# A change to a kernel

A Trainium2 kernel in raw Bass for eight cores. Each change is traced through the code before it is run; then its result is given, and at the end why.

## The inputs

From the reference program:

~~~python
kernel_name = 'mk_adj_ffn_d1_adj_r2_69e2d6'
~~~

The reference program's inputs, by name, type and shape, before any split over the cores:

~~~text
x: float32 [8, 1024, 256]
adj: int32 [8, 1024, 1024]
L0_gnn_attn_w: float32 [3, 512]
L0_gnn_attn_b: float32 [3]
L0_gnn_W1: float32 [3, 256, 1024]
L0_gnn_b1: float32 [3, 1024]
L0_gnn_W2: float32 [3, 1024, 256]
L0_gnn_b2: float32 [3, 256]
L0_gnn_g1: float32 [3, 256]
L0_gnn_beta1: float32 [3, 256]
L0_gnn_g2: float32 [3, 256]
L0_gnn_beta2: float32 [3, 256]
L0_ffn_ln_g: float32 [256]
L0_ffn_ln_b: float32 [256]
L0_ffn_attn_w: float32 [256, 256]
L0_ffn_attn_b: float32 [256]
L0_ffn_gate_w: float32 [8, 256]
L0_ffn_fc1_w: float32 [8, 1024, 256]
L0_ffn_fc1_b: float32 [8, 1024]
L0_ffn_fc2_w: float32 [8, 256, 1024]
L0_ffn_fc2_b: float32 [8, 256]
L0_ffn_next_w: float32 [256, 256]
L0_ffn_next_b: float32 [256]
~~~

## The kernel

This version passes the check below. Parts that the changes do not touch are left out, as marked.

~~~python
from contextlib import ExitStack
import concourse.bass as bass
from concourse import mybir
P = 128
F32 = mybir.dt.float32
BF16 = mybir.dt.bfloat16
F16 = mybir.dt.float16
I32 = mybir.dt.int32
ALU = mybir.AluOpType
ACT = mybir.ActivationFunctionType
CORES = 8
EPS = 1e-5
SLOPE = 0.2
NOT_NBR = 2.0 ** 100
LEAST = -(2.0 ** 120)
W_SCALE, IN_SCALE = 2.0 ** 8, 2.0 ** 4
def adj_ffn_kernel(nc, x, adj, attn_rows, attn_b, w1, w2, bias1, b2_rows, rows, norm_cols, ffn_cols, out_cols,
                   attn_w, next_w, eye, out):
    N, D = x.shape
    NT = N // P
    L = attn_rows.shape[0]
    KD = D // P
    STAGES = w1.shape[0]
    HID = w1.shape[2]
    KH = HID // P
    UR = 4
    U = UR * P
    HALVES = NT // UR
    GNN = L * HALVES
    W_SLOTS = 3
    HID_BANKS = 4
    W_CHUNK, W_BUFS = 1024, 4
    W1_CHUNKS = KD * HID // W_CHUNK
    CHUNKS = 2 * W1_CHUNKS
    assert HALVES == 2 and STAGES == L + HALVES and N == NT * P
    with ExitStack() as ctx:
        def sb(name, shape, dt=F32):
            return ctx.enter_context(nc.sbuf_tensor(name, shape, dt))
        def sem(name):
            return ctx.enter_context(nc.semaphore(name))
        X = sb("X", [P, NT, D + 1])
# ... lines 42 to 75 left out
        G = sb("G", [P, NT])
        H = sb("H", [P, NT])
        near_G = sb("near_G", [P, UR])
        near_H = sb("near_H", [P, UR])
        G_drop = sb("G_drop", [P, UR])
        near_sum = sb("near_sum", [P, UR, D + 1])
        factor = sb("factor", [P, UR])
        rden = sb("rden", [P, NT])
        NORMS = 4
        stats = sb("stats", [P, NORMS, NT, 6])
        mv = sb("mv", [P, NORMS, NT, 2])
        var_e = sb("var_e", [P, NORMS, NT])
        rstd = sb("rstd", [P, NORMS, NT])
        shift = sb("shift", [P, NORMS, NT])
        neg_half = sb("neg_half", [P, NT])
        eps_row = sb("eps_row", [P, NT])
        act_tick = sb("act_tick", [P, 1])
        zero_row = sb("zero_row", [P, NT])
        rise_row = sb("rise_row", [P, NT])
        far_col = sb("far_col", [P, 1])
        tick_in = sb("tick_in", [P, 1])
        ones = sb("ones", [1, P])
        first_row = sb("first_row", [1, 2 * D])
        prob_words = prob[:, :, :, :].rearrange("p a t u -> p (a t u)")
        adj_in = prob_words.bitcast(I32).rearrange("p (t n) -> p t n", t=NT)
# ... lines 101 to 104 left out
        H_row = hT_rest
        x_raw = h
        b2_rows_in = near_sum[:, 0:L, 0:D]
        x_in, z2 = nbr_words[:, 0], nbr_words[:, 1]
        nbr_t_words = nbr_t[:, :, :].rearrange("p t n -> p (t n)").bitcast(F32).rearrange("p (s d u) -> p s d u", d=KD, u=U)
        oT, yT = nbr_t_words[:, 0:2], nbr_t_words[:, 2]
        agg = [ctx.enter_context(nc.psum_tensor(f"agg{i}", [P, 512], F32)) for i in range(UR)]
        ff = [ctx.enter_context(nc.psum_tensor(f"ff{i}", [P, 512], F32)) for i in range(2)]
        work = [ctx.enter_context(nc.psum_tensor(f"work{i}", [P, 512], F32)) for i in range(2)]
# ... lines 114 to 119 left out
        def hid_bank(u, k):
            if u < GNN:
                return ((work[0], work[1], agg[2], agg[3]), (work[0], agg[0], agg[1], work[1]))[u % HALVES][k % HID_BANKS]
            return ((work[0], work[1], agg[2], agg[3]), (work[0], work[1], agg[0], agg[1]))[u - GNN][k % HID_BANKS]
        def nbr_bank(it):
            return (agg[0], agg[1], agg[3], agg[0])[it] if it < UR else work[0]
        x_loaded = [sem(f"x_loaded{i}") for i in range(HALVES)]
        adj_loaded = [sem(f"adj_loaded{i}") for i in range(NT)]
# ... lines 128 to 130 left out
        first_row_spread = sem("first_row_spread")
        attn_row_ready = sem("attn_row_ready")
        rows_in = sem("rows_in")
        later_rows_in = sem("later_rows_in")
        consts_in = sem("consts_in")
        chunk_in = [sem(f"chunk_in{i}") for i in range(W_BUFS)]
        xin_loaded = sem("xin_loaded")
        stored = sem("stored")
        ident_ready = sem("ident_ready")
        norm_consts = sem("norm_consts")
        ones_set = sem("ones_set")
        far_set = sem("far_set")
        cols_scaled = sem("cols_scaled")
        nbr_made = sem("nbr_made")
        nbr_ready = sem("nbr_ready")
        nbrt_done = sem("nbrt_done")
        nbrt_ready = sem("nbrt_ready")
        var_ready = [sem(f"var_ready{i}") for i in range(NORMS + 1)]
        rstd_ready = [sem(f"rstd_ready{i}") for i in range(NORMS + 1)]
        shift_ready = [sem(f"shift_ready{i}") for i in range(NORMS + 1)]
        START = NORMS
        xn_ready = [sem(f"xn_ready{i}") for i in range(HALVES)]
        s_ready = sem("s_ready")
        s_done = sem("s_done")
# ... lines 155 to 199 left out
        out_ready = sem("out_ready")
        table_loaded = sem("table_loaded")
        dve_step = sem("dve_step")
        pool_step = sem("pool_step")
        assert L == 3
        block = ctx.enter_context(nc.Block())
        def splits(l):
            return ((0, CHUNKS + W1_CHUNKS), (CHUNKS + W1_CHUNKS, 3 * CHUNKS), (3 * CHUNKS, 4 * CHUNKS),
                    (4 * CHUNKS, STAGES * CHUNKS))[l]
        DVE_MASKS = [((0,) if l == 0 else (UR,), (2, 4, 7) if l == 0 else (3,))[half] for l in range(L) for half in range(HALVES)]
        def masks_before(u, t, by_dve):
            by = lambda v, n: sum((i in DVE_MASKS[v]) == by_dve for i in range(n))
            return sum(by(v, NT) for v in range(u)) + by(u, t + 1)
        OUT_COLS = (((0, U),), ((0, U // 2), (U // 2, U)))
        y_bank = (ff, work)
        next_bank = ((agg[2], agg[3]), (agg[0], agg[1]))
        def half_rows(tensor, half):
            return tensor[half * U:(half + 1) * U, :].rearrange("(p q) d -> p q d", q=UR)
        def tile_cols(row, t):
            half, q = divmod(t, UR)
            return row[:, half * U:(half + 1) * U].rearrange("p (x q) -> p q x", q=UR)[:, q]
        @block.sync
        def _(sp):
            def load_chunk(c):
                s, i = divmod(c, CHUNKS)
                if c >= W_BUFS:
                    sp.wait_ge(w_split, c - W_BUFS + 1)
                if i < W1_CHUNKS:
                    k = W_CHUNK // HID
                    src = w1[s].rearrange("(k p) n -> p k n", p=P)[:, i * k:(i + 1) * k]
                else:
                    k = W_CHUNK // D
                    src = w2[s].rearrange("(k p) n -> p k n", p=P)[:, (i - W1_CHUNKS) * k:(i - W1_CHUNKS + 1) * k]
                sp.dma_start(chunk[:, c % W_BUFS].rearrange("p (k n) -> p k n", k=k), src).then_inc(chunk_in[c % W_BUFS], 16)
            sp.dma_start(x_raw[:, 0:UR], half_rows(x, 0)).then_inc(x_loaded[0], 16)
            sp.dma_start(x_raw[:, UR:NT], half_rows(x, 1)).then_inc(x_loaded[1], 16)
            for t in range(NT):
                half, q = divmod(t, UR)
# ... lines 238 to 261 left out
        def _(pool):
            steps = [0]
            def step(ins):
                steps[0] += 1
                ins.then_inc(pool_step, 1)
                pool.wait_ge(pool_step, steps[0])
            def power(kind, a, b, count):
                which = kind % NORMS
                pool.wait_ge(var_ready[kind], count)
                step(pool.tensor_tensor(var_e[:, which, a:b], mv[:, which, a:b, 1], eps_row[:, a:b], ALU.add))
                pool.tensor_tensor(rstd[:, which, a:b], var_e[:, which, a:b], neg_half[:, a:b], ALU.pow)\
                    .then_inc(rstd_ready[kind], 1)
            def own_edge(it):
                pool.wait_ge(nbr_made, it + 1)
                own = tile_cols(nbr[:, it], it)
                pool.tensor_tensor(own, own, off_diag[:], ALU.mult).then_inc(nbr_ready, 1)
            def mask(u, t):
                l, half = divmod(u, HALVES)
                if t in DVE_MASKS[u]:
                    return
                if l == 0:
                    pool.wait_ge(nbrt_ready, (half + 1) * UR)
                pool.wait_ge(t_ready, u * NT + t + 1)
                pool.tensor_tensor(prob[:, 1 - half, t], prob[:, 1 - half, t], nbr_t[:, t, half * U:(half + 1) * U], ALU.subtract)\
                    .then_inc(masked, 1)
            def add_b2(u, r):
                l, half = divmod(u, HALVES)
                t = half * UR + r
                pool.wait_ge(turn_done, (u + 1) * KD)
                step(pool.tensor_tensor(h[:, t], h[:, t], row_s[:, l, 0], ALU.mult))
                pool.tensor_tensor(h[:, t], h[:, t], row_s[:, l, 1], ALU.add).then_inc(eb_ready, 1)
            def affine(u, r):
                l, half = divmod(u, HALVES)
                t = half * UR + r
                pool.wait_ge(z_ready, u * UR + r + 1)
                step(pool.tensor_tensor(X[:, t, 0:D], h[:, t], row_s[:, l, 2], ALU.mult))
                pool.tensor_tensor(X[:, t, 0:D], X[:, t, 0:D], row_s[:, l, 3] if l < L - 1 else x_in[:, t], ALU.add)\
                    .then_inc(x_ready, 1)
            pool.memset(neg_half[:], -0.5).then_inc(norm_consts, 1)
            pool.memset(eps_row[:], EPS).then_inc(norm_consts, 1)
            pool.wait_ge(norm_consts, 2)
            power(START, 0, UR, 1)
            pool.wait_ge(ident_in, 16)
            pool.tensor_copy(ident16[:], ident[:]).then_inc(ident_ready, 1)
            step(pool.tensor_scalar(off_diag[:], ident[:], -1.0, 1.0, ALU.mult, ALU.add))
            power(START, UR, NT, 2)
            for it in range(UR):
                own_edge(it)
            pool.wait_ge(rstd_ready[START], HALVES)
            for t in range(NT):
                pool.tensor_scalar(X[:, t, 0:D], x_raw[:, t], mv[:, 0, t, 0:1], rstd[:, 0, t:t + 1], ALU.subtract, ALU.mult)\
                    .then_inc(xn_ready[t // UR], 1)
                if t in (UR - 1, UR + 2, NT - 1):
                    own_edge((UR, UR + 1, UR + 2)[(UR - 1, UR + 2, NT - 1).index(t)])
            for l in range(L):
                A, B = HALVES * l, HALVES * l + 1
                for t in range(UR if l else 0, NT):
                    mask(A, t)
                    if l == 0 and t == 1:
                        own_edge(UR + 3)
                for t in range(NT):
                    mask(B, t)
                for r in range(UR):
                    power(0, r, r + 1, A * UR + r + 1)
                for r in range(UR):
                    power(0, UR + r, UR + r + 1, B * UR + r + 1)
                    if l == L - 1 and r % 2:
                        pool.wait_ge(xin_loaded, HALVES * 16)
                        for t in range(UR + 2) if r == 1 else range(UR + 2, NT):
                            step(pool.tensor_tensor(x_in[:, t], x_in[:, t], row_s[:, l, 3], ALU.add))
                if l == 0:
                    pool.wait_ge(rows_in, 2 * 16)
                    for i in range(L):
                        step(pool.tensor_tensor(row_s[:, i, 1], row_s[:, i, 1], b2_rows_in[:, i], ALU.add))
                for r in range(UR):
                    add_b2(A, r)
                for r in range(UR):
                    add_b2(B, r)
                for half in range(HALVES):
                    u, t0 = HALVES * l + half, half * UR
                    if l < L - 1 and half:
                        for do, r in ((power, 0), (mask, 0), (power, 1), (affine, 0), (power, 2), (mask, 1), (power, 3), (mask, 2),
                                      (affine, 1), (affine, 2), (mask, 3), (affine, 3)):
                            if do is power:
                                power(1, t0 + r, t0 + r + 1, u * UR + r + 1)
                            else:
                                do(u if do is affine else u + 1, r)
                    elif half == 0:
                        for r in range(UR + 1):
                            if r < UR:
                                power(1, t0 + r, t0 + r + 1, u * UR + r + 1)
                            if r:
                                affine(u, r - 1)
                            if l == L - 1 and r == UR - 1:
                                power(2, 0, 1, 1)
# ... lines 357 to 366 left out
        def _(dve):
# ... lines 368 to 370 left out
            def step(ins):
                steps[0] += 1
                ins.then_inc(dve_step, 1)
                return steps[0]
            def need(n):
                dve.wait_ge(dve_step, n)
            def reduce(in0, in1, op0, op1, start, accum):
                junks[0] += 1
                slot = junks[0] % 2
                if junk_steps[slot]:
                    need(junk_steps[slot])
                n = in0.shape[-1]
                junk_steps[slot] = step(dve.tensor_tensor_reduce(junk[:, slot, 0:n], in0, in1, 1.0, start, op0, op1, accum))
                return junk_steps[slot]
            def ask_rstd(kind, t, src, done=True):
                which = kind % NORMS
                need(step(dve.bn_stats(stats[:, which, t], src)))
                ins = dve.bn_aggr(mv[:, which, t], stats[:, which, t])
                if done:
                    ins.then_inc(var_ready[kind], 1)
            def make_shift(kind, a, b):
                which = kind % NORMS
                dve.scalar_tensor_tensor(shift[:, which, a:b], mv[:, which, a:b, 0], -1.0, rstd[:, which, a:b], ALU.mult, ALU.mult)\
                    .then_inc(shift_ready[kind], 1)
            def columns(l, half):
                a, b = half * UR, (half + 1) * UR
                dve.wait_ge(s_ready, l * NT + b)
                step(dve.scalar_tensor_tensor(s8[:, a:b], s_ij[:, a:b, 1], 1.0 - SLOPE, zero_row[:, a:b], ALU.mult, ALU.add))
                step(dve.scalar_tensor_tensor(s2[:, a:b], s_ij[:, a:b, 1], SLOPE, zero_row[:, a:b], ALU.mult, ALU.add))
                dve.scalar_tensor_tensor(c8[:, a:b], s_ij[:, a:b, 0], attn_bias[:, l:l + 1], rise_row[:, a:b], ALU.add, ALU.mult)\
                    .then_inc(cols_ready, 1)
# ... lines 402 to 416 left out
            LATE_ROWS = (range(UR, NT), range(UR + 2, NT), range(UR + 2, NT))
            def make_guard(a, b, um, g, h, done):
                c = c8[:, a:b]
                need(steps[0])
                step(dve.scalar_tensor_tensor(g_part[:, a:b], um, -SLOPE, c, ALU.mult, ALU.add))
                need(step(dve.scalar_tensor_tensor(h_part[:, a:b], um, -1.0, c, ALU.mult, ALU.subtract)))
                step(dve.scalar_tensor_tensor(g, um, -1.0, g_part[:, a:b], ALU.mult, ALU.min))
                dve.scalar_tensor_tensor(h, um, -SLOPE, h_part[:, a:b], ALU.mult, ALU.min).then_inc(done, 1)
            def guard(u):
                a, b = u % HALVES * UR, (u % HALVES + 1) * UR
                dve.wait_ge(cols_ready, u + 1)
                make_guard(a, b, u_half[:, 1, a:b], G[:, a:b], H[:, a:b], guard_ready)
                if u >= HALVES and u % HALVES == 0:
                    need(steps[0])
                    dve.tensor_tensor(G_drop[:], G[:, a:b], near_G[:], ALU.subtract).then_inc(drop_ready, 1)
            def guard_near(l):
                dve.wait_ge(cols_ready, l * HALVES + 1)
                make_guard(0, UR, u_half[:, 0, 0:UR], near_G[:], near_H[:], near_guard)
            def scores(u, t):
                l, half = divmod(u, HALVES)
                bank = g_bank[half]
                if l and half == 0 and t < UR:
                    bank = near_g_bank
                    if t == 0:
                        dve.wait_ge(near_bcast, l)
                        dve.wait_ge(near_h_copied, l)
                        dve.wait_ge(cols_ready, l * HALVES + 1)
                elif t == (UR if l and half == 0 else 0):
                    dve.wait_ge(bcast_done, u + 1)
                    dve.wait_ge(h_copied, u + 1)
                    dve.wait_ge(cols_ready, (l + 1) * HALVES if u else 1)
                if u == 0 and t == UR:
                    dve.wait_ge(cols_ready, HALVES)
                dve.scalar_tensor_tensor(prob[:, 1 - half, t], bank[:, 0:U], s8[:, t:t + 1], H_row[:, half], ALU.add, ALU.max)\
                    .then_inc(t_ready, 1)
                if t in DVE_MASKS[u]:
                    if u < HALVES:
                        dve.wait_ge(nbrt_ready, (half + 1) * UR)
                    dve.wait_ge(t_ready, u * NT + t + 1)
                    dve.tensor_tensor(prob[:, 1 - half, t], prob[:, 1 - half, t], nbr_t[:, t, half * U:(half + 1) * U], ALU.subtract)\
                        .then_inc(dve_masked, 1)
            def first_sums(u, rows):
# ... lines 459 to 474 left out
                for r in rows:
                    need(done[r])
                    dve.scalar_tensor_tensor(h[:, tile[r]], sums[r][:, 0:D], rden[:, tile[r]:tile[r] + 1], X[:, tile[r], 0:D],
                                             ALU.mult, ALU.add).then_inc(agg_moved, 1)
                for r in rows:
                    dve.wait_ge(agg_moved, u * UR + r + 1)
                    done[r] = step(dve.bn_stats(stats[:, 0, tile[r]], h[:, tile[r]]))
                for r in rows:
                    need(done[r])
                    dve.bn_aggr(mv[:, 0, tile[r]], stats[:, 0, tile[r]]).then_inc(var_ready[0], 1)
            def first_shift(u, r):
                dve.wait_ge(rstd_ready[0], u * UR + r + 1)
                t = u % HALVES * UR + r
                make_shift(0, t, t + 1)
            def turned_low(u, d):
                l, half = divmod(u, HALVES)
                dve.wait_ge(hT_high, u * KD + d + 1)
                dve.tensor_tensor(inT[:, half, 1, d], turn_bank[half][d][:, 0:U], inT[:, half, 0, d], ALU.subtract).then_inc(hT_low, 1)
            def hidden_low(u, k):
                dve.wait_ge(hid_high, u * KH + k + 1)
                dve.tensor_tensor(hid[:, k, 1], hid_bank(u, k)[:, 0:U], hid[:, k, 0], ALU.subtract).then_inc(hid_low, 1)
            def split_low(c):
                s, i = divmod(c, CHUNKS)
                w, i = divmod(i, W1_CHUNKS)
                a, b = i * W_CHUNK, (i + 1) * W_CHUNK
                high, low = [(w1s, w2s)[w][:, s % W_SLOTS, j].rearrange("p k n -> p (k n)")[:, a:b] for j in range(2)]
                dve.wait_ge(w_high, c + 1)
                dve.scalar_tensor_tensor(low, chunk[:, c % W_BUFS], W_SCALE, high, ALU.mult, ALU.subtract).then_inc(w_split, 1)
            def second_sum(u, r):
                l, half = divmod(u, HALVES)
                t = half * UR + r
                n = u * UR + r + 1
                dve.wait_ge(sums_done, n)
                dve.wait_ge(eb_ready, n)
                dve.scalar_tensor_tensor(h[:, t], ff[r % 2][:, 0:D], 1.0 / W_SCALE, h[:, t], ALU.mult, ALU.add)\
                    .then_inc(ff_moved, 1)
            def second_stats(u, r):
# ... lines 512 to 517 left out
                need(n)
                dve.bn_aggr(mv[:, 1, t], stats[:, 1, t]).then_inc(var_ready[1], 1)
                if l + 1 < L:
                    reduce(h[:, t], attn_row[:, l + 1, 0], ALU.mult, ALU.add, 0.0, s_raw[:, t, 0:1])
                    need(steps[0])
                    step(dve.scalar_tensor_tensor(s_mid[:, t], neg_sum[:, l + 1], mv[:, 1, t, 0:1], s_raw[:, t], ALU.mult, ALU.add))
            def second_shift(u, r):
                l, half = divmod(u, HALVES)
                t = half * UR + r
                if l + 1 < L:
                    need(steps[0])
                dve.wait_ge(rstd_ready[1], u * UR + r + 1)
                if l + 1 < L:
                    dve.scalar_tensor_tensor(s_ij[:, t], s_mid[:, t], rstd[:, 1, t:t + 1], zero_row[:, 0:2], ALU.mult, ALU.add)\
                        .then_inc(s_ready, 1)
                make_shift(1, t, t + 1)
            def front_stats(f, r):
                dve.wait_ge(x_ready, (GNN - HALVES + f) * UR + r + 1)
                ask_rstd(2, f * UR + r, X[:, f * UR + r, 0:D])
            def front_first(f, r):
                t = f * UR + r
                dve.wait_ge(rstd_ready[2], t + 1)
                dve.tensor_scalar(h[:, t], X[:, t, 0:D], mv[:, 2, t, 0:1], rstd[:, 2, t:t + 1], ALU.subtract, ALU.mult)\
                    .then_inc(n1_ready, 1)
                dve.wait_ge(n1_ready, t + 1)
                ask_rstd(3, t, h[:, t])
            def front_shift(f, r):
                t = f * UR + r
                dve.wait_ge(rstd_ready[3], t + 1)
                make_shift(3, t, t + 1)
            def front_second(f, r):
                t = f * UR + r
                dve.wait_ge(rstd_ready[3], t + 1)
                dve.tensor_scalar(z2[:, t], h[:, t], mv[:, 3, t, 0:1], rstd[:, 3, t:t + 1], ALU.subtract, ALU.mult)\
                    .then_inc(front_ready, 1)
            def attention_out(f):
                for d in range(KD):
                    dve.wait_ge(attn_done, f * KD + d + 1)
                    dve.wait_ge(front_moved, f * 3 * KD + d + 1)
                    n = step(dve.scalar_tensor_tensor(xfT[:, d], work[d][:, 0:U], ffn_col[:, 2, d:d + 1], xfT[:, d],
                                                      ALU.add, ALU.add))
                    need(n)
                    need(step(dve.tensor_scalar(inT[:, f, 0, d], xfT[:, d], IN_SCALE, None, ALU.mult)))
                    dve.scalar_tensor_tensor(inT[:, f, 1, d], xfT[:, d], IN_SCALE, inT[:, f, 0, d], ALU.mult, ALU.subtract)\
                        .then_inc(xa_split, 1)
            def output(f):
                dve.wait_ge(front_moved, (f + 1) * 3 * KD)
                for i, (a, b) in enumerate(OUT_COLS[f]):
                    for n in range(KD):
                        dve.wait_ge(o_gelu, (f + i) * KD + n + 1)
                        dve.tensor_tensor(oT[:, f, n, a:b], oT[:, f, n, a:b], x1T[:, f, n, a:b], ALU.add).then_inc(out_ready, 1)
            def score_rows(part):
                if part == 0:
                    dve.wait_ge(rows_in, 2 * 16)
                    dve.wait_ge(later_rows_in, 16)
                    for i in range(1, L):
                        for w in range(2):
                            reduce(row_s[:, i - 1, 3], attn_row[:, i, w], ALU.mult, ALU.add, 0.0, k_dot[:, i, w:w + 1])
                    need(steps[0])
                    step(dve.tensor_tensor(attn_bias[:, 1:L], attn_bias[:, 1:L], k_dot[:, 1:L, 0], ALU.add))
                if part == 1:
                    for i in range(1, L):
                        for w in range(2):
                            step(dve.tensor_tensor(attn_row[:, i, w], attn_row[:, i, w], row_s[:, i - 1, 2], ALU.mult))
                if part == 2:
                    need(steps[0])
                    step(dve.tensor_reduce(neg_sum[:, 1:L], attn_row[:, 1:L], mybir.AxisListType.X, ALU.add))
                if part == 3:
                    need(steps[0])
                    step(dve.tensor_tensor(attn_bias[:, 1:L], attn_bias[:, 1:L], k_dot[:, 1:L, 1], ALU.add))
                    need(step(dve.tensor_scalar(neg_sum[:, 1:L], neg_sum[:, 1:L], -1.0, None, ALU.mult)))
            def start_dots(w, a, b):
                for t in range(a, b):
                    reduce(x_raw[:, t], attn_row[:, 0, w], ALU.mult, ALU.add, 0.0, s_raw[:, t, w:w + 1])
            def start_scores(w, a, b):
                need(steps[0])
                need(step(dve.scalar_tensor_tensor(s_mid[:, a:b, w], mv[:, 0, a:b, 0], neg_sum[:, 0, w:w + 1], s_raw[:, a:b, w],
                                                   ALU.mult, ALU.subtract)))
                dve.wait_ge(rstd_ready[START], HALVES)
                return dve.scalar_tensor_tensor(s_ij[:, a:b, w], s_mid[:, a:b, w], -1.0, rstd[:, 0, a:b], ALU.mult, ALU.mult)
            dve.memset(ones[:], 1.0).then_inc(ones_set, 1)
            dve.memset(X[:, :, D:D + 1], 1.0).then_inc(ones_set, 1)
            step(dve.memset(zero_row[:], 0.0))
            step(dve.memset(rise_row[:], 1.0 - SLOPE))
            dve.memset(tick_in[:], 0.0).then_inc(far_set, 1)
            dve.memset(far_col[:], NOT_NBR).then_inc(far_set, 1)
            for half in range(HALVES):
                tiles = range(half * UR, (half + 1) * UR)
                dve.wait_ge(x_loaded[half], 16)
                for t in tiles:
                    step(dve.bn_stats(stats[:, 0, t], x_raw[:, t]))
                need(steps[0])
                for t in tiles:
                    ins = dve.bn_aggr(mv[:, 0, t], stats[:, 0, t])
                ins.then_inc(var_ready[START], 1)
                if half == 0:
                    dve.wait_ge(attn_row_ready, 1)
                    step(dve.tensor_reduce(neg_sum[:, 0:1], attn_row[:, 0:1], mybir.AxisListType.X, ALU.add))
                start_dots(1, half * UR, (half + 1) * UR)
            start_scores(1, 0, NT).then_inc(s_ready, NT)
            start_dots(0, 0, UR)
            need(step(start_scores(0, 0, UR)))
            dve.wait_ge(bias_in, 16)
            columns(0, 0)
            for l in range(L):
                A, B = HALVES * l, HALVES * l + 1
                chunks = iter(range(*splits(l)))
                if l == 0:
                    for it in range(0, UR, 2):
                        for half in range(HALVES):
# ... lines 628 to 654 left out
                    for it in late:
                        row_max(l, 0, it)
                        if it == late[0]:
                            scores(A, UR + 2)
                        row_max(l, 1, it)
                    guard(B)
                    scores(A, UR + 3)
                for t in range(NT):
                    scores(B, t)
                if l == 0:
                    dve.wait_ge(consts_in, 6 * 16)
                    dve.tensor_scalar(norm_col[:], norm_col[:], IN_SCALE, None, ALU.mult).then_inc(cols_scaled, 1)
                first_sums(A, (0, 1))
                first_sums(A, (2, 3))
                for r in range(UR):
                    first_shift(A, r)
                if l == 0:
                    split_low(next(chunks))
                    split_low(next(chunks))
                first_sums(B, (0, 1))
                if 0 < l < L - 1:
                    split_low(next(chunks))
                first_shift(B, 0)
                first_shift(B, 1)
                for d in range(KD):
                    turned_low(A, d)
                first_sums(B, (2, 3))
                first_shift(B, 2)
                first_shift(B, 3)
                for k in range(KH):
                    hidden_low(A, k)
                    if l == 0 and k in (0, 1) or l and 2 <= k < (5, 6)[l - 1]:
                        split_low(next(chunks))
                    elif l == 0 and k in (2, 3):
                        score_rows(k)
                turned_low(B, 0)
                for r in range(UR):
                    second_sum(A, r)
                    if r:
                        second_shift(A, r - 1)
                    second_stats(A, r)
                    if r == 1:
                        turned_low(B, 1)
                    if l < 2 and r == 1:
                        split_low(next(chunks))
                second_shift(A, UR - 1)
                if l + 1 < L:
# ... lines 702 to 762 left out
        def _(act):
            tables = [0]
            def table(function):
                if tables[0]:
                    act.wait_ge(table_loaded, tables[0])
                act.activation(act_tick[:], tick_in[:], function).then_inc(table_loaded, 1)
                tables[0] += 1
            def normalise(kind, count, dst, src, t, done):
                which = kind % NORMS
                act.wait_ge(shift_ready[kind], count)
                act.activation(dst, src, ACT.Identity, scale=rstd[:, which, t:t + 1], bias=shift[:, which, t:t + 1])\
                    .then_inc(done, 1)
            def neighbours(it):
                act.wait_ge(adj_loaded[it], 16)
                act.activation(nbr[:, it], adj_in[:, (it + UR) % NT], ACT.Relu, scale=-NOT_NBR, bias=far_col[:, 0:1]).then_inc(nbr_made, 1)
            def neighbours_turned(it):
                act.wait_ge(nbrt_done, it + 1)
                src = nbr_bank(it)[:, :].bitcast(BF16).rearrange("p (t n) -> p t n", n=P)
                act.activation(nbr_t[:, :, it * P:(it + 1) * P], src, ACT.Copy).then_inc(nbrt_ready, 1)
            def copy_s(l, half):
                if l == 0:
                    act.wait_ge(guard_ready, 1)
                else:
                    act.wait_ge(ff_moved, (l * HALVES - 1) * UR + 1)
                act.activation(first_s[:, half], s_bank[half][:, 0:U], ACT.Copy).then_inc(s_copied, 1)
            def copy_h(u):
                act.wait_ge(h_bcast, u + 1)
                if u >= HALVES and u % HALVES == 0:
                    act.wait_ge(t_ready, u * NT + UR)
                act.activation(H_row[:, u % HALVES], h_bank[:, 0:U], ACT.Copy).then_inc(h_copied, 1)
            def copy_near_h(l):
                act.wait_ge(near_h_bcast, l)
                act.activation(H_row[:, 0], near_h_bank[:, 0:U], ACT.Copy).then_inc(near_h_copied, 1)
            def make_factor(l):
                act.wait_ge(drop_ready, l)
                act.activation(factor[:], G_drop[:], ACT.Exp).then_inc(factor_ready, 1)
            def move_near(l, r):
                act.wait_ge(near_agg_done, (l - 1) * UR + r + 1)
                act.activation(near_sum[:, r], agg[r][:, 0:D + 1], ACT.Copy).then_inc(near_moved, 1)
            def exps(u, t):
                by_dve = t in DVE_MASKS[u]
                act.wait_ge(dve_masked if by_dve else masked, masks_before(u, t, by_dve))
                act.activation(prob[:, 1 - u % HALVES, t], prob[:, 1 - u % HALVES, t], ACT.Exp, bias=s2[:, t:t + 1])\
                    .then_inc(probs_ready, 1)
            def first_norm(u, r):
                t = u % HALVES * UR + r
                normalise(0, u * UR + r + 1, h[:, t], h[:, t], t, h_ready)
            def second_norm(u, r):
                t = u % HALVES * UR + r
                normalise(1, u * UR + r + 1, h[:, t], h[:, t], t, z_ready)
            def turned(u):
                l, half = divmod(u, HALVES)
                for d in range(KD):
                    bank = turn_bank[half][d][:, 0:U]
                    act.wait_ge(turn_done, u * KD + d + 1)
                    act.activation(bank, bank, ACT.Identity, scale=norm_col[:, l, 0, d:d + 1], bias=norm_col[:, l, 1, d:d + 1])\
                        .then_inc(hT_scaled, 1)
                    act.wait_ge(hT_scaled, u * KD + d + 1)
                    act.activation(inT[:, half, 0, d], bank, ACT.Copy).then_inc(hT_high, 1)
            def gelu(u, k):
                n = u * KH + k
                stage = u // HALVES if u < GNN else L + u - GNN
                bank = hid_bank(u, k)[:, 0:U]
                act.wait_ge(hid_done, n + 1)
                act.activation(bank, bank, ACT.Gelu, bias=bias1s[:, stage, k:k + 1],
                               scale=1.0 / (W_SCALE * IN_SCALE)).then_inc(gelu_done, 1)
            def hidden_high(u, k):
                n = u * KH + k
                act.wait_ge(gelu_done, n + 1)
                act.activation(hid[:, k, 0], hid_bank(u, k)[:, 0:U], ACT.Copy).then_inc(hid_high, 1)
            def hidden(u, k):
                if k == KH - 1:
                    hidden_high(u, k - 1)
                gelu(u, k)
                if 0 < k < KH - 1:
                    hidden_high(u, k - 1)
                if k == KH - 1:
                    hidden_high(u, k)
            def split_high(c):
                s, i = divmod(c, CHUNKS)
                w, i = divmod(i, W1_CHUNKS)
                high = (w1s, w2s)[w][:, s % W_SLOTS, 0].rearrange("p k n -> p (k n)")[:, i * W_CHUNK:(i + 1) * W_CHUNK]
                act.wait_ge(chunk_in[c % W_BUFS], (c // W_BUFS + 1) * 16)
                act.activation(high, chunk[:, c % W_BUFS], ACT.Copy, scale=W_SCALE).then_inc(w_high, 1)
            def front_second(f, r):
                t = f * UR + r
                normalise(3, t + 1, z2[:, t], h[:, t], t, front_ready)
            def front_moves(f, a, b):
                for i in range(a, b):
                    which, d = divmod(i, KD)
                    act.wait_ge(front_done, f * 3 * KD + i + 1)
                    if which == 0:
                        act.activation(xfT[:, d], agg[d][:, 0:U], ACT.Copy).then_inc(front_moved, 1)
                    elif which == 1:
                        act.activation(nT[:, d], agg[2 + d][:, 0:U], ACT.Identity, scale=ffn_col[:, 0, d:d + 1],
                                       bias=ffn_col[:, 1, d:d + 1]).then_inc(front_moved, 1)
                    else:
                        act.activation(x1T[:, f, d], agg[d][:, 0:U], ACT.Copy).then_inc(front_moved, 1)
            def expert_out(f, d, i=0):
                a, b = OUT_COLS[f][i]
                act.wait_ge(sums_done, GNN * UR + (f + i) * KD + d + 1)
                act.activation(yT[:, d, a:b], y_bank[i][d][:, 0:b - a], ACT.Identity, scale=1.0 / W_SCALE, bias=out_col[:, f, d:d + 1])\
                    .then_inc(yT_ready, 1)
            def last_gelu(f, i=0):
                a, b = OUT_COLS[f][i]
                for n in range(KD):
                    act.wait_ge(next_done, (f + i) * KD + n + 1)
                    act.activation(oT[:, f, n, a:b], next_bank[i][n][:, 0:b - a], ACT.Gelu, bias=out_col[:, HALVES, n:n + 1])\
                        .then_inc(o_gelu, 1)
            act.dma_start(first_row[:], attn_rows[0:1].rearrange("l w d -> l (w d)")).then_inc(first_row_in, 16)
            act.dma_start(ident[:], eye).then_inc(ident_in, 16)
            act.dma_start(attn_bias[:], attn_b.partition_broadcast(P)).then_inc(bias_in, 16)
            act.wait_ge(far_set, 2)
            table(ACT.Exp)
            act.wait_ge(first_row_spread, 1)
            act.activation(attn_row[:, 0].rearrange("p w d -> p (w d)"), h_bank[:, 0:2 * D], ACT.Copy).then_inc(attn_row_ready, 1)
            for it in range(UR):
                neighbours(it)
            for it in range(UR):
                neighbours_turned(it)
            neighbours(UR)
            copy_s(0, 0)
            for l in range(L):
                A, B = HALVES * l, HALVES * l + 1
                chunks = iter(range(*splits(l)))
                if l:
                    make_factor(l)
                copy_h(A)
                if l == 0:
                    neighbours(UR + 1)
                    neighbours(UR + 2)
                else:
                    exps(A, UR - 1)
                for t in range(UR if l else 0, NT):
                    exps(A, t)
                    if l and t == UR:
                        for r in range(UR):
                            move_near(l, r)
                    if l and UR < t:
                        split_high(next(chunks))
                    if t == (NT - 2, NT - 2, NT - 2)[l]:
                        copy_h(B)
                    if l == 0 and t < UR:
                        neighbours_turned(UR + t)
                    if l == 0 and t == 0:
                        neighbours(UR + 3)
                for t in range(NT):
                    exps(B, t)
                    if l == 0 and t % 2:
                        split_high(next(chunks))
                table(ACT.Gelu)
                for r in range(UR):
                    first_norm(A, r)
                if l:
                    split_high(next(chunks))
                else:
                    act.wait_ge(consts_in, 6 * 16)
                    act.wait_ge(cols_scaled, 1)
# ... lines 921 to 979 left out
        def _(pe):
            def turn_neighbours(it):
                pe.wait_ge(nbr_ready, it + 1)
                if it == UR - 1 or it > UR:
                    pe.wait_ge(nbrt_ready, it if it > UR else 1)
                bank = nbr_bank(it)[:, :].bitcast(BF16)
                for t in range(NT):
                    ins = pe.transpose(bank[:, t * P:(t + 1) * P], tile_cols(nbr[:, it], t), ident16[:])
                ins.then_inc(nbrt_done, 1)
            def s_rows(l, half):
                for r in range(UR):
                    t = half * UR + r
                    pe.wait_ge(s_ready, l * NT + t + 1)
                    ins = pe.transpose(tile_cols(s_bank[half][:, 0:U], r), s_ij[:, t, 1:2].to_broadcast([P, P]), ident[:])
                ins.then_inc(s_done, 1)
            def broadcast(u):
                half = u % HALVES
                pe.wait_ge(guard_ready, u + 1)
                if u == 0:
                    pe.wait_ge(attn_row_ready, 1)
                if half:
                    pe.wait_ge(h_copied, u)
                    if u == 1:
                        pe.wait_ge(nbrt_ready, NT)
                for bank, col, done in ((h_bank, H, h_bcast), (g_bank[half], G, bcast_done)):
                    for r in range(UR):
                        t = half * UR + r
                        ins = pe.transpose(bank[:, r * P:(r + 1) * P], col[:, t:t + 1].to_broadcast([P, P]), ident[:])
                    ins.then_inc(done, 1)
            def broadcast_near(l):
                pe.wait_ge(near_guard, l)
                pe.wait_ge(hT_low, l * HALVES * KD)
                pe.wait_ge(hid_low, (l * HALVES - 1) * KH + KH - 2)
                for bank, col, done in ((near_h_bank, near_H, near_h_bcast), (near_g_bank, near_G, near_bcast)):
                    for r in range(UR):
                        ins = pe.transpose(bank[:, r * P:(r + 1) * P], col[:, r:r + 1].to_broadcast([P, P]), ident[:])
                    ins.then_inc(done, 1)
            def aggregate(u, r, t):
                l, half = divmod(u, HALVES)
                if r == 0:
                    pe.wait_ge(probs_ready, u * NT + t + 1)
                    if l == 0:
                        pe.wait_ge(xn_ready[t // UR], t % UR + 1)
                        pe.wait_ge(ones_set, 2)
                    else:
# ... lines 1025 to 1041 left out
            def turn(u):
                half = u % HALVES
                pe.wait_ge(agg_moved, (u + 1) * UR)
                for d in range(KD):
                    for r in range(UR):
                        t = half * UR + r
                        if d == 0:
                            pe.wait_ge(h_ready, u * UR + r + 1)
                        ins = pe.transpose(turn_bank[half][d][:, r * P:(r + 1) * P], h[:, t, d * P:(d + 1) * P], ident[:])
                    ins.then_inc(turn_done, 1)
            PARTS = ((0, 0), (1, 0), (0, 1))
            def hidden(u, k):
# ... lines 1054 to 1064 left out
                for i, j in PARTS:
                    for d in range(KD):
                        if k == 0 and u < GNN:
                            pe.wait_ge(hT_low if j else hT_high, u * KD + d + 1)
                        ins = pe.matmul(hid_bank(u, k)[:, 0:U], w1s[:, slot, i, d, k * P:(k + 1) * P], inT[:, half, j, d],
                                        start=(d == 0 and i + j == 0), stop=(d == KD - 1 and j == 1))
                ins.then_inc(hid_done, 1)
            FIRST_TWO = ((0, 0, KH - 2), (1, 0, KH - 4), (0, KH - 2, KH), (1, KH - 4, KH))
# ... lines 1073 to 1090 left out
            def front_turn(f, a, b):
                pe.wait_ge(front_ready, (f + 1) * UR)
                for i in range(a, b):
                    which, d = divmod(i, KD)
                    if which == 2:
                        pe.wait_ge(front_moved, f * 3 * KD + d + 1)
                    for r in range(UR):
                        t = f * UR + r
                        src = (h[:, t], z2[:, t], X[:, t, 0:D])[which]
                        dst = agg[d + 2 * (which == 1)][:, 0:U].rearrange("p (x q) -> p q x", q=UR)[:, r]
                        ins = pe.transpose(dst, src[:, d * P:(d + 1) * P], ident[:])
                    ins.then_inc(front_done, 1)
            def attention(f):
                pe.wait_ge(hid_low, (GNN + f) * KH)
                for d in range(KD):
                    for c in range(KD):
                        pe.wait_ge(front_moved, f * 3 * KD + KD + c + 1)
                        ins = pe.matmul(work[d][:, 0:U], attn_ws[:, c, d * P:(d + 1) * P], nT[:, c], start=(c == 0), stop=(c == KD - 1))
                    ins.then_inc(attn_done, 1)
# ... lines 1110 to 1129 left out
            def last_product(f, i=0):
                a, b = OUT_COLS[f][i]
                for c in range(KD):
                    pe.wait_ge(yT_ready, (f + i) * KD + c + 1)
                    for n in range(KD):
                        if f and c == 0 and i == 0:
                            pe.wait_ge(o_gelu, n + 1)
                        ins = pe.matmul(next_bank[i][n][:, 0:b - a], next_ws[:, c, n * P:(n + 1) * P], yT[:, c, a:b],
                                        start=(c == 0), stop=(c == KD - 1))
                        if c == KD - 1:
                            ins.then_inc(next_done, 1)
# ... lines 1141 to 1149 left out
            for l in range(L):
                A, B = HALVES * l, HALVES * l + 1
# ... lines 1152 to 1154 left out
                for t in range(NT):
                    for r in range(UR):
                        aggregate(A, r, t)
                    if l and t == 0:
                        s_rows(l, 1)
                    if l and t == 2:
                        broadcast(A)
                    if l == 0 and t < UR - 1:
                        turn_neighbours(UR + 1 + t)
                    if t == (NT - 3, NT - 3, NT - 3)[l]:
                        broadcast(B)
                for pair in ((0, 1), (2, 3)):
                    for t in range(NT):
                        for r in pair:
                            aggregate(B, r, t)
                        if pair[0] and t == NT - 4:
                            turn(A)
                for k in range(KH):
                    hidden(A, k)
# ... lines 1174 to 1211 left out
def kernel(**inputs):
# ... lines 1213 to 1216 left out
    B, N, D = a["x"].shape
    E = a["L0_ffn_fc1_w"].shape[0]
    L = a["L0_gnn_W1"].shape[0]
    HALVES = 2
    def columns(v):
        return np.swapaxes(v.reshape(*v.shape[:-1], v.shape[-1] // P, P), -1, -2)
# ... lines 1223 to 1249 left out
    args = [nc.dram_tensor(f"in_{k}", maps[0][k].shape, mybir.dt.from_np(maps[0][k].dtype), kind="ExternalInput").ap() for k in order]
    out = nc.dram_tensor("out", (D // P, P, N), F32, kind="ExternalOutput").ap()
# ... lines 1252 to 1255 left out
~~~

## The check

Each version is built for the chip and then run in the instruction-level simulator with its race detector on. The run must end, and the outputs must be finite and agree with the reference within bounds. A version can fail by a data race, a semaphore race, a deadlock, NaN or inf, wrong values, a read of memory that it has not written, or a refusal by the build. The simulator fills memory that was never written with NaN and refuses most reads of bytes that still belong to an earlier tile.

## Change 1, to the kernel above

~~~diff
--- before.py
+++ after.py
@@ -84,11 +84,8 @@
         NORMS = 4
         stats = sb("stats", [P, NORMS, NT, 6])
         mv = sb("mv", [P, NORMS, NT, 2])
-        var_e = sb("var_e", [P, NORMS, NT])
         rstd = sb("rstd", [P, NORMS, NT])
         shift = sb("shift", [P, NORMS, NT])
-        neg_half = sb("neg_half", [P, NT])
-        eps_row = sb("eps_row", [P, NT])
         act_tick = sb("act_tick", [P, 1])
         zero_row = sb("zero_row", [P, NT])
         rise_row = sb("rise_row", [P, NT])
@@ -137,7 +134,6 @@
         xin_loaded = sem("xin_loaded")
         stored = sem("stored")
         ident_ready = sem("ident_ready")
-        norm_consts = sem("norm_consts")
         ones_set = sem("ones_set")
         far_set = sem("far_set")
         cols_scaled = sem("cols_scaled")
@@ -268,8 +264,7 @@
             def power(kind, a, b, count):
                 which = kind % NORMS
                 pool.wait_ge(var_ready[kind], count)
-                step(pool.tensor_tensor(var_e[:, which, a:b], mv[:, which, a:b, 1], eps_row[:, a:b], ALU.add))
-                pool.tensor_tensor(rstd[:, which, a:b], var_e[:, which, a:b], neg_half[:, a:b], ALU.pow)\
+                pool.tensor_scalar(rstd[:, which, a:b], mv[:, which, a:b, 1], EPS, -0.5, ALU.add, ALU.pow)\
                     .then_inc(rstd_ready[kind], 1)
             def own_edge(it):
                 pool.wait_ge(nbr_made, it + 1)
@@ -297,9 +292,6 @@
                 step(pool.tensor_tensor(X[:, t, 0:D], h[:, t], row_s[:, l, 2], ALU.mult))
                 pool.tensor_tensor(X[:, t, 0:D], X[:, t, 0:D], row_s[:, l, 3] if l < L - 1 else x_in[:, t], ALU.add)\
                     .then_inc(x_ready, 1)
-            pool.memset(neg_half[:], -0.5).then_inc(norm_consts, 1)
-            pool.memset(eps_row[:], EPS).then_inc(norm_consts, 1)
-            pool.wait_ge(norm_consts, 2)
             power(START, 0, UR, 1)
             pool.wait_ge(ident_in, 16)
             pool.tensor_copy(ident16[:], ident[:]).then_inc(ident_ready, 1)
~~~

### Trace

1. The hunks in order.
 - Allocation: `var_e` [P, 4, NT], `neg_half` [P, NT] and `eps_row` [P, NT] are gone from SBUF.
 - Semaphores: `norm_consts` is gone.
 - `power`: the pair (add into `var_e` through `step`, then pow with `neg_half`) becomes one `pool.tensor_scalar(rstd..., mv[..., 1], EPS, -0.5, ALU.add, ALU.pow)` that increments `rstd_ready[kind]`.
 - Pool prologue: two memsets and `pool.wait_ge(norm_consts, 2)` are gone.

2. Is any removed name still used? `neg_half`, `eps_row` and `var_e` occur in the printed code only in their declarations, the prologue and `power`. `norm_consts` occurs only in its declaration and the prologue. The DVE printed parts (`ask_rstd`, `make_shift`, `start_scores`) read `mv`, `rstd`, `stats`. The elided `second_stats` and `first_sums` show `mv[:, 1, t]` and `stats` around the gap; nothing printed points to `var_e`. The left-out lines cannot be checked further.

3. Space: three buffers are freed. NT = 8 gives 4*8*4 = 128 bytes plus 32 plus 32, 192 bytes less per partition. Nothing grows. Later buffers shift by multiples of 32 bytes, so fp32 alignment stays.

4. Operands of the new instruction. Form: out, in0, scalar1, scalar2, op0, op1, as in `pool.tensor_scalar(off_diag[:], ident[:], -1.0, 1.0, ALU.mult, ALU.add)` in the same queue. Input `mv[:, which, a:b, 1]` is [P, b-a] with element step 2, fp32; output `rstd[:, which, a:b]` is [P, b-a]. Both lie in SBUF, so the ban on GpSimd in PSUM is not touched. ALU.pow was already run on Pool as a tensor_tensor; ALU.add too. Is pow as second op of tensor_scalar with an immediate refused? Both scalars are fp32 immediates, and the op order gives (var + EPS) ^ -0.5. Mixing add, an arithmetic op, with pow, also arithmetic, joins no bitwise class. The Trainium skill does not say anything against pow there; this stays a small residual.

5. Values: for var = 1, before: (1 + 1e-5)^-0.5. After: the same with an fp32 intermediate. EPS was stored as fp32 by the memset, and an immediate is fp32 as well. Operands are not reversed: pow(in, scalar) has base in and exponent -0.5; reversed it would need an explicit flag. Variance is non-negative, so the base is at least 1e-5 and no NaN arises.

6. Counts of `rstd_ready`. START: `power(START, 0, UR, 1)` and `power(START, UR, NT, 2)` give 2, matching `pool.wait_ge(rstd_ready[START], HALVES)` and DVE's same wait. Kind 0: one per call, l=0 A r=0 count 1, B r=3 count 8; DVE waits `u * UR + r + 1`. Kinds unchanged, one increment per call as before.

7. Counts of `pool_step`. `steps[0]` is a Python counter raised only in `step`; removing one call removes its increment and its wait together. First remaining `step` is `off_diag`: value 1, wait 1. Later values are consistent. Does another engine wait on `pool_step` with a hard number? No printed line outside `step` and its declaration names it.

8. Did the removed step wait order something else? In `power` it drained the add before the pow. Pool instructions across Q7 cores are not ordered by program order, so earlier un-waited Pool writes matter where a later Pool instruction reads or writes them. The step's wait covered its own instruction, and in-order completion per core could have covered earlier ones. Candidate pairs follow.

9. Prologue: `tensor_copy(ident16)` is waited by nothing on Pool until `own_edge`, which reads `off_diag`, covered by its own `step`. The `off_diag` step precedes `power(START, UR, NT, 2)`. Normalised X tiles read `rstd[:, 0, t]` after the wait on `rstd_ready[START]` at 2. This closes the new in-flight write.

10. `power(1, ...)` followed by `affine(u, r)`: affine waits for `z_ready`, its own steps bracket h into X. Its second op writes X with `x_ready`; the following power touches `mv` and `rstd` only. `mask(u + 1, r)` writes `prob`, waiting on `t_ready`. `add_b2` reads h after `turn_done` and has its own step. In l=2, `x_in` is updated under `step` before affine reads it. In l=0, `row_s[:, i, 1]` is updated under `step` before `add_b2`. None leaned on the wait inside power.

11. Reuse of slots: rewriting `rstd[:, 0, t]` at l=0 after START. Readers are Pool's X normalisation (t = 0..7) and DVE `start_scores`. Is the Pool read finished when power(0, ...) writes? `var_ready[0]` comes from `first_sums`, after PE aggregation, which waited on `xn_ready`, so those reads completed; DVE reads precede via `s_ready` and scores. Previously the pow write had the same predecessors through `var_ready`. For kinds 1 to 3, which = kind % 4 is distinct; START = 4 maps to 0. Next layer's `rstd[:, 0, t]` rewrite: ACT's `first_norm` read it, followed by `h_ready`, PE, and layers of waits before `var_ready[0]` again.

12. `mv` is read directly at the pow now; the old add read it under the same wait. A later `bn_aggr` to `mv[:, 0, t]` at l=0 could have been tied by `var_e` completion, but `rstd_ready` now marks completion of that very read, and it is stronger.

13. Weighing: the riskiest new access is Pool's fused add and pow reading `mv`, closed by `pool.wait_ge(var_ready[kind], count)` and published by `rstd_ready`. The residual is a builder refusal of pow there or a hidden use of a removed name. A pass is the forecast.

Verdict before the run: it passes the check (chance of passing: 91 in 100).

### Result

The version was refused by the build.

~~~text
AssertionError: tensor_scalar on nc.gpsimd: op0=add and op1=pow must each be one of bypass, add, subtract, mult, max, min, is_equal, is_gt, is_ge, is_le, is_lt, the Pool engine's TENSOR_SCALAR op set (neuron-cc: NCC_IXCG966 "Instruction engine check failed (Pool)"; a bit-vector op pair is a Vector-engine-only form there, NCC_IBIR766). not_equal and the bit-vector ops run on nc.vector.tensor_scalar; divide, pow, mod and abs_max on neither engine's tensor_scalar
  line 1244, in kernel: adj_ffn_kernel(nc, *args, out)
  line 257, in adj_ffn_kernel: @block.gpsimd
  line 295, in _: power(START, 0, UR, 1)
  line 267, in power: pool.tensor_scalar(rstd[:, which, a:b], mv[:, which, a:b, 1], EPS, -0.5, ALU.add, ALU.pow)\
~~~

## Trying a fix

The build refuses `pool.tensor_scalar(rstd..., EPS, -0.5, ALU.add, ALU.pow)` at line 267, first reached from `power(START, 0, UR, 1)` at line 295. The message allows `add` but not `pow` in Pool's tensor_scalar, and says that `pow` is in neither engine's. Step 4 raised this and left it as a residual. The original computed `pow` by `pool.tensor_tensor` with `neg_half`, which the build accepted. A repair that keeps `pow` on Pool needs that form and a written exponent tensor. The EPS add may stay a tensor_scalar with an immediate, so `eps_row` stays removed. Its result can go into `rstd` and be raised in place, so `var_e` stays removed. `step` must order the add before the pow and the `neg_half` memset before its readers; `norm_consts` stays removed. No other printed Pool tensor_scalar uses `pow`.

~~~diff
--- before.py
+++ after.py
@@ -87,4 +87,5 @@
         rstd = sb("rstd", [P, NORMS, NT])
         shift = sb("shift", [P, NORMS, NT])
+        neg_half = sb("neg_half", [P, NT])
         act_tick = sb("act_tick", [P, 1])
         zero_row = sb("zero_row", [P, NT])
@@ -265,5 +266,6 @@
                 which = kind % NORMS
                 pool.wait_ge(var_ready[kind], count)
-                pool.tensor_scalar(rstd[:, which, a:b], mv[:, which, a:b, 1], EPS, -0.5, ALU.add, ALU.pow)\
+                step(pool.tensor_scalar(rstd[:, which, a:b], mv[:, which, a:b, 1], EPS, None, ALU.add))
+                pool.tensor_tensor(rstd[:, which, a:b], rstd[:, which, a:b], neg_half[:, a:b], ALU.pow)\
                     .then_inc(rstd_ready[kind], 1)
             def own_edge(it):
@@ -293,4 +295,5 @@
                 pool.tensor_tensor(X[:, t, 0:D], X[:, t, 0:D], row_s[:, l, 3] if l < L - 1 else x_in[:, t], ALU.add)\
                     .then_inc(x_ready, 1)
+            step(pool.memset(neg_half[:], -0.5))
             power(START, 0, UR, 1)
             pool.wait_ge(ident_in, 16)
~~~

The add is in the allowed set and the pow returns to its accepted tensor_tensor form. Each `rstd_ready` increment still follows the final pow, and `step` counts its own increments. The add now writes `rstd` earlier than the old pow did, but after the same `var_ready` wait, which follows the earlier readers. Space stays below the original. A small risk is the `None` second scalar on Pool, printed only for DVE, or an order hidden in left-out lines. Chance of passing: 94 in 100.

The patched version passed the check.

The run confirms that the patched version passes; it was not run on a chip. The patch cures the fault for the check. It gives up the single fused instruction and keeps `var_e`, `eps_row` and `norm_consts` removed, 160 bytes less per partition. No run tested either `step` wait alone. That the `var_ready` wait "follows the earlier readers" rests partly on left-out lines. No other printed place needs mending.

## Why change 1 failed

What decides the case is the op set of one instruction on one engine: an op that Pool accepts in `tensor_tensor` need not be in the set of its `tensor_scalar`. The rule comes from the build's message. Operand values, strides, memory and semaphores play no part. Before the change, two `tensor_tensor` instructions protected these lines, because both constants came as filled rows and no immediate form was used. Pool's `off_diag` `tensor_scalar`, with `ALU.mult, ALU.add`, stays inside the set.

On a chip. The build refuses this version, so no program exists and nothing reaches a chip.

The trace in hindsight. The forecast was wrong. Step 4 went to the right line and asked whether pow as second op is refused. It then leaned on two precedents: pow in a Pool `tensor_tensor`, and the `off_diag` `tensor_scalar`. The first is another instruction and the second carries only mult and add, so neither admits pow in `tensor_scalar`. Grouping add and pow as arithmetic named no rule that admits the pair, and a missing objection is no permission. Step 13 kept the refusal as a residual only.

The printed code held a hint: a [P, NT] row `neg_half` filled with one constant, used only as the exponent tensor of `ALU.pow`, may be there because an immediate exponent is not accepted. It was no proof, since `eps_row` was a constant row too and the patched version replaces it with an immediate.

Step 5 also states that a reversed pow would need an explicit flag, which nothing printed supports. Step 9 reads as if `own_edge` waited for the `ident16` copy; the printed `own_edge` waits for `nbr_made` only and does not touch `ident16`. Step 12 calls the new `rstd_ready` stronger, but before the change the add that read `mv` was waited for through `step` ahead of the pow, so `rstd_ready` already implied that this read was complete. None of these slips bears on the refusal. The counts in steps 3, 6 and 7 (192 bytes, 2 for START, 1 to 8 for kind 0 at l = 0, `off_diag` at 1) hold.

To carry over. When a Pool `tensor_tensor` with a constant-filled operand is folded into a `tensor_scalar` immediate, check each op against the set that `tensor_scalar` accepts on that engine; the same op accepted in `tensor_tensor` proves nothing, and pow is accepted in neither engine's `tensor_scalar`.
